# A change to a kernel

A Trainium2 kernel in raw Bass. Each change is traced through the code before it is run; then its result is given, and at the end why.

## The inputs

From the reference program:

~~~python
kernel_name = 'mk_gnn_ffn_d4_gnn_r32_3b1894'
~~~

The reference program's inputs, by name, type and shape:

~~~text
x: float32 [256, 768]
src: int32 [8192]
dst: int32 [8192]
edge_type_34: int32 [8192]
L0_gnn_W1: float32 [768, 6144]
L0_gnn_a_src1: float32 [8, 768]
L0_gnn_a_dst1: float32 [8, 768]
L0_gnn_b1: float32 [6144]
L0_gnn_W2: float32 [6144, 768]
L0_gnn_a_src2: float32 [1, 768]
L0_gnn_a_dst2: float32 [1, 768]
L0_gnn_b2: float32 [768]
L0_ffn_fc1_w: float32 [96, 768]
L0_ffn_fc1_b: float32 [96]
L0_ffn_fc2_w: float32 [768, 96]
L0_ffn_fc2_b: float32 [768]
L0_ffn_gate_pair: float32 [6, 2, 768]
L0_ffn_atom_in_w: float32 [5, 96, 768]
L0_ffn_atom_in_b: float32 [5, 96]
L0_ffn_atom_out_w: float32 [5, 768, 96]
L0_ffn_atom_out_b: float32 [5, 768]
L0_ffn_balance_bias: float32 [6, 2]
L1_gnn_W1: float32 [768, 6144]
L1_gnn_a_src1: float32 [8, 768]
L1_gnn_a_dst1: float32 [8, 768]
L1_gnn_b1: float32 [6144]
L1_gnn_W2: float32 [6144, 768]
L1_gnn_a_src2: float32 [1, 768]
L1_gnn_a_dst2: float32 [1, 768]
L1_gnn_b2: float32 [768]
L1_ffn_W1: float32 [512, 768]
L1_ffn_b1: float32 [512]
L1_ffn_W2: float32 [768, 512]
L1_ffn_b2: float32 [768]
L1_ffn_Wo: float32 [768, 768]
L1_ffn_bo: float32 [768]
L1_ffn_gamma: float32 [768]
L1_ffn_beta: float32 [768]
L2_gnn_W: float32 [768, 768]
L2_gnn_b: float32 [768]
L2_ffn_router_w: float32 [768, 8]
L2_ffn_router_b: float32 [8]
L2_ffn_w1: float32 [8, 768, 64]
L2_ffn_w2: float32 [8, 768, 64]
L2_ffn_w3: float32 [8, 64, 768]
L3_gnn_W_rel: float32 [34, 768, 768]
L3_gnn_W_root: float32 [768, 768]
L3_gnn_b_rgcn: float32 [768]
L3_gnn_W_gcn: float32 [768, 768]
L3_gnn_b_gcn: float32 [768]
L3_ffn_Wr: float32 [768, 8]
L3_ffn_br: float32 [8]
L3_ffn_W1: float32 [8, 768, 96]
L3_ffn_b1: float32 [8, 96]
L3_ffn_W2: float32 [8, 96, 768]
L3_ffn_b2: float32 [8, 768]
L3_ffn_ln_g: float32 [768]
L3_ffn_ln_b: float32 [768]
~~~

## The kernel

This version passes the check below. Parts that the changes do not touch are left out, as marked.

~~~python
from contextlib import ExitStack, contextmanager
import numpy as np
import concourse.bass as bass
from concourse import mybir
FP32 = mybir.dt.float32
BF16 = mybir.dt.bfloat16
FP32R = mybir.dt.float32r
INT32 = mybir.dt.int32
UINT32 = mybir.dt.uint32
ALU = mybir.AluOpType
ACT = mybir.ActivationFunctionType
AX = mybir.AxisListType
P = 128
N = 256
M = N // P
D = 768
K = D // P
E = 8192
ET = E // P
G = 4
RING = 3
HEADS = 8
# ... lines 23 to 30 left out
NCLS, ATOMS, FH = 6, 5, 96
INNER = 512
# ... lines 33 to 35 left out
CLASS_COLS = ATOMS * FH + 2 * NCLS
class Steps:
    def __init__(self, eng, sem):
        self.eng, self.sem, self.base, self.n = eng, sem, 0, 0
# ... lines 40 to 44 left out
    def loop(self, first, last, each):
        before = self.n
        with self.eng.Fori(first, last) as i:
            self.base, self.n = (i - first) * each + before, 0
            yield i
            assert self.n == each, self.n
        self.base, self.n = 0, before + (last - first) * each
def gnn_ffn_kernel(nc, t):
    ctx = ExitStack()
    with ctx:
        def sb(name, shape, dt=FP32):
            return ctx.enter_context(nc.sbuf_tensor(name, shape, dt))
        def sem(name):
            return ctx.enter_context(nc.semaphore(name))
        w_in = sb("w_in", [P, 2, 3, D])
        w_hi = sb("w_hi", [P, 2, K, D], FP32R)
        w_lo = sb("w_lo", [P, 2, K, D], FP32R)
        x_sb = sb("x_sb", [P, M, D])
        xT_hi = sb("xT_hi", [P, K, N], FP32R)
        xT_lo = sb("xT_lo", [P, K, N], FP32R)
        h_hi = sb("h_hi", [P, M, D], FP32R)
        h_lo = sb("h_lo", [P, M, D], FP32R)
        hid_hi = sb("hid_hi", [P, K, N], FP32R)
        hid_lo = sb("hid_lo", [P, K, N], FP32R)
        z_b = sb("z_b", [P, K, N])
        h_sb = z_b[:, :, :].rearrange("p (m a) n -> p m (a n)", m=M)
        neg_b = sb("neg_b", [P, K, N])
        xn = neg_b[:, :, :].rearrange("p (m a) n -> p m (a n)", m=M)
        b1_head = sb("b1_head", [P, K])
# ... lines 74 to 83 stand in the diff
        ones = sb("ones", [P, P])
        tril = sb("tril", [P, P])
        zero = sb("zero", [P, 512], BF16)
# ... lines 87 to 104 left out
        cnt = sb("cnt", [P, 2, M, N])
# ... lines 106 to 109 left out
        scal = sb("scal", [P, 4])
        scores_b = sb("scores_b", [P, 2, M, N])
# ... lines 112 to 115 left out
        aT_hi = sb("aT_hi", [P, M, N], FP32R)
        aT_lo = sb("aT_lo", [P, M, N], FP32R)
# ... lines 118 to 123 left out
        gp = hbias_bc[0:2 * NCLS, :]
        gnorm = sb("gnorm", [2 * NCLS, 1])
        gdiag = sb("gdiag", [2 * NCLS, 2 * NCLS])
        gsel = sb("gsel", [NCLS, 2, NCLS])
# ... lines 128 to 136 stand in the diff
        rb = sb("rb", [P, 8])
        lg = sb("lg", [P, 16, M, 8])
        outb = spare[:, 0:D].bitcast(BF16).rearrange("p (m n) -> p m n", m=M)
        deg = sb("deg", [P, M])
# ... lines 141 to 159 left out
        bank = [ctx.enter_context(nc.psum_tensor(f"bank{i}", [P, 512], FP32)) for i in range(8)]
# ... lines 161 to 165 left out
        w_high = [sem("w_high_0"), sem("w_high_1")]
        w_low = [sem("w_low_0"), sem("w_low_1")]
# ... lines 168 to 173 stand in the diff
        dve_step, pool_step, act_step = sem("dve_step"), sem("pool_step"), sem("act_step")
        consts = sem("consts")
# ... lines 176 to 180 left out
        e_cntT, e_deg, e_std, e_dinv = sem("e_cntT"), sem("e_deg"), sem("e_std"), sem("e_dinv")
        e_cntT_high, e_cntT_low = sem("e_cntT_high"), sem("e_cntT_low")
        seeded = sem("seeded")
        ln_var, ln_std, ln_xn, ln_t, ln_high, ln_low = [sem("ln_" + s) for s in ("var", "std", "xn", "t", "high", "low")]
        h_mm, h_kept, h_high, h_low = sem("h_mm"), sem("h_kept"), sem("h_high"), sem("h_low")
        scored, src_row, masked, exped, normed = [sem(s) for s in ("scored", "src_row", "masked", "exped", "normed")]
        aT_mm, aT_high, aT_low = sem("aT_mm"), sem("aT_high"), sem("aT_low")
        hid_high, hid_low = sem("hid_high"), sem("hid_low")
        att_mm, z_kept, z_neg, z_exp, elu = sem("att_mm"), sem("z_kept"), sem("z_neg"), sem("z_exp"), sem("elu")
        sum_mm, att2_mm, out_ready = sem("sum_mm"), sem("att2_mm"), sem("out_ready")
# ... lines 191 to 194 left out
        gp_diag, gp_turned, gp_high, gp_low = sem("gp_diag"), sem("gp_turned"), sem("gp_high"), sem("gp_low")
# ... lines 196 to 202 left out
        C_GAT, C_FFN0, C_FFN1, C_GCN2, C_FFN2, C_ROOT, C_REL, C_GCN3, C_FFN3 = (0, 20), 18, 38, 41, 42, 45, 46, 81, 82
        def nth(c):
            return c - 1 if c < C_GAT[1] else c - 3
        NTH_GAT = (0, 18)
        def half_of(c):
            return c % 2
        SHAPES = {C_FFN0: (P, (3, 3), (ATOMS + 1) * FH), C_FFN0 + 1: (FH + 1, (3, 3), D), C_FFN1: (P, (3, 3), INNER),
                  C_FFN1 + 1: (P, (3, 1), D), C_FFN2: (P, (3, 3), INNER), C_FFN2 + 1: (P, (3, 3), INNER),
                  C_FFN2 + 2: (P, (3, 1), D), C_FFN3 + 1: (HID3 + 1, (3, 3), D), C_FFN3 + 2: (HID3 + 1, (1, 1), D)}
        WHOLE = (P, (3, 3), D)
# ... lines 213 to 220 left out
        NODE_BANKS = [[(3, 0, 512, 0), (5, 0, 256, 512)], [(6, 0, 512, 0), (7, 0, 256, 512)]]
        SUM_BANKS = [[(0, 0, 512, 0), (2, 0, 256, 512)], [(1, 0, 512, 0), (2, 256, 512, 512)]]
        TURNED = [((2, 3), (1, 4)), ((0, 1), (4, 2)), ((0, 1), (2, 4)), ((0, 1), (2, 4)), ((2, 4), (6, 7)), ((0, 1), (4, 3)), ((1, 4), (6, 7))]
        PIECES = ((0, 512), (512, D))
# ... lines 225 to 230 left out
        SUMMED = [(0, SUM_BANKS[0][1]), (1, SUM_BANKS[1][1]), (0, SUM_BANKS[0][0]), (1, SUM_BANKS[1][0])]
# ... lines 232 to 301 left out
        def _(pool):
# ... lines 303 to 334 left out
            def add(b, g):
                pool.wait_ge(e_added, b * (16 * G) + (16 * g + 16))
# ... lines 337 to 340 left out
            def batch(b):
                index(b)
                for g in range(G):
                    add(b, g)
            pool.wait_ge(consts, NCONST)
            step(pool.tensor_copy(dump_i[:, :], pcol[:, :]))
            pool.wait_ge(cleared, 16 * 4)
# ... lines 348 to 355 stand in the diff
            n = nth(C_REL + REL)
            for p in range(2):
                pool.wait_ge(w_high[p], n)
                pool.wait_ge(w_low[p], n)
                for k in range(3):
                    pool.indirect_dma_start(
                        out=w_in[:, p, k, :], out_offset=None, in_=t["L3_gnn_W_rel"],
                        in_offset=bass.IndirectOffsetOnAxis(ap=xrow_i[:, 3 * p + k:3 * p + k + 1], axis=0)).then_inc(w_gathered[p], 16)
                if p == 0:
                    pool.wait_ge(e_added, 16 * ET + 16)
# ... lines 366 to 371 left out
        def _(pe):
            def mm(out, lhsT, rhs, start=True, stop=True, **kw):
                return pe.matmul(out, lhsT, rhs, start=start, stop=stop, **kw)
            def mm3(outs, lhsT, start, stop, **kw):
                for a in range(2):
                    for out, rhs in outs:
                        for b in range(2 - a):
                            last = mm(out, lhsT[a], rhs[b], start and a + b == 0, stop and a == 1, **kw)
                return last
            def part(hi, lo, *idx):
                return hi[idx], lo[idx]
# ... lines 383 to 387 left out
            def seed(banks):
                for b in banks:
                    last = mm(bank[b][:, :], zero[:, 0:P], zero[:, :], True, False, skip_group_check=True)
                return last
            def idle(b, n):
                for _ in range(n):
                    mm(bank[b][:, :], zero[:, 0:P], zero[:, :])
# ... lines 395 to 419 left out
            def nodes(m, banks, lhs, rhs, ready=lambda k: None):
                n = len(lhs)
                for k in range(n):
                    ready(k)
                    last = mm3([(bank[b][:, c0:c1], rhs(k, o, o + c1 - c0)) for (b, c0, c1, o) in banks[m]],
                               lhs[k], k == 0, k == n - 1)
                return last
            def node_tile(hi, lo, m, ks):
                return [(hi[:, k, m * P:(m + 1) * P], lo[:, k, m * P:(m + 1) * P]) for k in range(ks)]
            def of_w(half, rows_=P):
                return lambda k, c0, c1: (w_hi[0:rows_, half, k, c0:c1], w_lo[0:rows_, half, k, c0:c1])
            def of_h(sm, c0, c1):
                return h_hi[:, sm, c0:c1], h_lo[:, sm, c0:c1]
            def spread(u):
                pe.wait_ge(scored, u + 1)
                for m in range(M):
                    last = mm(bank[7][:, m * P:(m + 1) * P], scal[:, m:m + 1].to_broadcast([P, P]), ident[:, :])
                last.then_inc(src_row, 1)
            def turn(u):
                pe.wait_ge(normed, u + 1)
                for sm in range(M):
# ... lines 441 to 449 stand in the diff
                    if m == 0 and k % 3 == 0:
                        pe.wait_ge(w_low[k // 3], n + 1)
# ... lines 452 to 470 left out
                def up_second(steps):
                    for m, k in steps:
                        if k == 0:
                            pe.wait_ge(h_high, 9 * layer * 4 + 2 * m + 2)
                        if k == 3:
                            pe.wait_ge(w_low[1], n0 + 3)
# ... lines 477 to 479 left out
                def down(h, n, i0, i1):
                    for i in range(i0, i1):
                        m, k = i // K, i % K
                        if m == 0 and k % 2 == 0:
                            pe.wait_ge(hid_low, (h + HEADS * layer) * 3 + (k // 2 + 1))
                        if m == 0 and k % 3 == 0:
                            pe.wait_ge(w_low[k // 3], n + 1)
                        last = mm3([(bank[b][:, c0_:c1], of_w(0)(k, o, o + c1 - c0_)) for (b, c0_, c1, o) in SUM_BANKS[m]],
                                   part(hid_hi, hid_lo, slice(0, P), k, slice(m * P, (m + 1) * P)), False,
# ... lines 489 to 513 stand in the diff
                            for sm in range(M):
                                last = mm3([(bank[b][:, (k % 2) * N:(k % 2 + 1) * N], part(aT_hi, aT_lo, slice(0, P), sm))],
                                           of_h(sm, k * P, (k + 1) * P), sm == 0, sm == M - 1)
                        last.then_inc(att_mm, 1)
                def rest_of_second():
# ... lines 519 to 523 left out
                    spread(1 + 9 * layer)
# ... lines 525 to 531 stand in the diff
                    spread(h + 9 * layer)
# ... lines 533 to 539 stand in the diff
                else:
                    second = [(m, k) for m in range(M) for k in range(K)]
# ... lines 542 to 548 left out
                turn(9 * layer)
# ... lines 550 to 556 stand in the diff
                attend((0, 1, 2))
                up_second(second[before_sum:])
                pe.wait_ge(z_kept, 3 * HEADS * layer + 3)
                seed((0, 1, 2))
                rest_of_second()
# ... lines 562 to 583 stand in the diff
            turn_tile(0, 1)
            seed((0,) * 12)
            def count_batch(b):
# ... lines 587 to 589 left out
                for g in range(G):
                    for m in range(M):
                        last = mm(bank[m][:, 0:N + REL], all_dst[:, b % RING, g, m * P:(m + 1) * P], all_src[:, b % RING, g, :],
                                  False, False, skip_group_check=True)
                last.then_inc(e_used, 1)
            def count(step_of):
# ... lines 596 to 611 left out
                for m in range(M):
# ... lines 613 to 621 stand in the diff
                    pe.wait_ge(ln_low, 4 + k // 3 + 1)
# ... lines 623 to 811 left out
            nodes(0, NODE_BANKS, hidden(0), w_out, hidden_low).then_inc(w_used, 1)
            for j, mark in enumerate((f_mm[3], w_used)):
                nodes(0, [[(6 + j, 0, HALF, j * HALF)]], hidden(1), w_out).then_inc(mark, 1)
        @block.scalar
        def _(act):
            act.dma_start(bias_bc[:, :], t["L0_gnn_b2"].partition_broadcast(P)).then_inc(ld_bias, 16)
# ... lines 818 to 824 stand in the diff
            def row_bc(out, dram, mark):
                act.dma_start(out, dram.partition_broadcast(P)).then_inc(mark, 16)
            def load_heads(layer, h):
                for j, a in enumerate(("a_src1", "a_dst1")):
                    row_bc(a_bc[:, j, :], t[f"L{layer}_gnn_{a}"][bass.ds(h, 1), :].rearrange("a n -> (a n)"), ld_a)
            def load_key(b):
                act.wait_ge(b_same, b)
# ... lines 832 to 838 stand in the diff
            def high(n, free, half, shape=WHOLE, parts=(0, 1), loaded=None):
                rows_, tiles, cols = shape
                act.wait_ge(w_used, free)
                for p in parts:
                    act.wait_ge(w_full[p], (n if loaded is None else loaded) * 16)
# ... lines 844 to 847 left out
            def high_chunk(c, parts=(0, 1)):
                high(nth(c), used(c - 2), half_of(c), SHAPES.get(c, WHOLE), parts, nth(c) - (1 if c > C_REL + REL else 0))
            deviations = [0]
            def deviation(*tiles):
                for m in tiles:
                    deviations[0] += 1
                    act.wait_ge(ln_var, deviations[0])
                    keep(std[:, m:m + 1], mv[:, m, 1:2], ln_std, ACT.Sqrt, bias=LN_EPS)
            def evict_tile(i, m):
                for half in range(2):
                    act.wait_ge(ln_t, 4 * i + 2 * m + half + 1)
                    keep(turned_half(xT_hi, m, half), turned_bank(i, m, half), ln_high)
            def tile_by_tile(i):
                for m in range(M):
                    deviation(m)
                    evict_tile(i, m)
# ... lines 864 to 866 left out
            def attend(u, ahead):
                act.wait_ge(masked, u + 1)
                for m in range(M):
                    keep(prob[:, m, :], leaky[:, m, :], exped, ACT.Exp, bias=small[:, m:m + 1])
                ahead()
                act.wait_ge(aT_mm, u + 1)
                keep(flat(aT_hi[:, :, :]), bank[7][:, :], aT_high)
            def gat(layer, after):
                c0, n0, b0 = C_GAT[layer], NTH_GAT[layer], layer * HEADS
                def head(h, ahead, first_head=False, second_head=False, last_head=False):
                    u = h + 9 * layer
                    for m in range(0 if layer or not first_head else M, M):
                        if m == 0:
                            act.wait_ge(h_mm, h + (HEADS * layer + 1))
                        else:
                            act.wait_ge(w_used, h * 2 + used(c0))
                        keep_tile(m, h_sb, h_kept)
# ... lines 884 to 889 stand in the diff
                        high(n0 + 3, c0 + 4, 0, parts=(0,))
                    attend(u, ahead)
                    if not first_head:
# ... lines 893 to 898 stand in the diff
                    else:
# ... lines 900 to 929 left out
                    elif not first_head:
# ... lines 931 to 955 stand in the diff
            high(1, 1, 0)
# ... lines 957 to 961 left out
            act.dma_start(key_rows.rearrange("b (g n) -> (b g) n", g=G), key_t[:, :]).then_inc(key_put, 16)
# ... lines 963 to 980 left out
            keep(ramp_sum[:, 1, :], bank[1][:, 0:N], e_kept)
# ... lines 982 to 989 stand in the diff
            act.wait_ge(f_dve[0], 1)
# ... lines 991 to 1000 left out
            act.wait_ge(w_used, used(C_FFN0))
# ... lines 1002 to 1018 left out
            deviation(0)
# ... lines 1020 to 1025 stand in the diff
            row_bc(bias_bc[:, :], t["L2_gnn_b"], ld_bias)
            for c in range(INNER // P):
                act.wait_ge(*((f_mm[1], 1) if c < 2 else (w_used, used(C_FFN1))))
# ... lines 1029 to 1032 left out
            for c in range(K):
                act.wait_ge(*((f_mm[1], 2 + c // 2) if c < 4 else (w_used, used(C_FFN1 + 1))))
# ... lines 1035 to 1141 left out
        def _(dve):
            step = Steps(dve, dve_step)
            add_, mul, mx = ALU.add, ALU.mult, ALU.max
            def tt(out, a, b, op):
                return dve.tensor_tensor(out, a, b, op)
            def ts(out, a, s1, op0, s2=None, op1=None):
                return dve.tensor_scalar(out, a, s1, s2, op0, op1) if op1 is not None else dve.tensor_scalar(out, a, s1, None, op0)
            def dot(out, a, b, acc, op0=mul, op1=add_):
                return dve.tensor_tensor_reduce(out=out, in0=a, in1=b, scale=1.0, scalar=0.0, op0=op0, op1=op1, accum_out=acc)
            def low_of(out, whole, high_, mark):
                tt(out, whole, high_.bitcast(FP32), ALU.subtract).then_inc(mark, 1)
            def low(n, half, shape=WHOLE, parts=(0, 1)):
                rows_, tiles, cols = shape
                for p in parts:
                    dve.wait_ge(w_high[p], n + 1)
                    low_of(w_lo[0:rows_, half, 3 * p:3 * p + tiles[p], 0:cols], w_in[0:rows_, p, 0:tiles[p], 0:cols],
                           w_hi[0:rows_, half, 3 * p:3 * p + tiles[p], 0:cols], w_low[p])
            def low_chunk(c, parts=(0, 1)):
                low(nth(c), half_of(c), SHAPES.get(c, WHOLE), parts)
# ... lines 1161 to 1175 left out
            def scaled(m, before=0):
                dve.wait_ge(ln_std, moments_taken[0] - before)
                step(dve.reciprocal(rstd[:, m:m + 1], std[:, m:m + 1]))
                ts(xn[:, m, :], x_sb[:, m, :], mv[:, m, 0:1], ALU.subtract, rstd[:, m:m + 1], mul).then_inc(ln_xn, 1)
# ... lines 1180 to 1183 left out
                step(ts(xn[:, m, :], x_sb[:, m, :], mv[:, m, 0:1], ALU.subtract, rstd[:, m:m + 1], mul))
            def low_tile(i, m):
# ... lines 1186 to 1191 stand in the diff
                    last = tt(x_sb[:, m, :], x_sb[:, m, :], bias_bc[:, :], add_)
                step(last)
            def boundary(i, stream, bias=None, after_first=lambda: None, before_last=lambda: None, both=False):
# ... lines 1195 to 1205 left out
                    scaled(1)
                before_last()
# ... lines 1208 to 1241 stand in the diff
                step(last)
                if layer == 1:
                    step(ts(small[:, 2:4], small[:, 2:4], 1e-16, add_))
                step(dve.reciprocal(small[:, 4:6], small[:, 2:4]))
# ... lines 1246 to 1254 stand in the diff
                    last = dve.tensor_scalar(same[:, g, :], key_row[:, g, :], key[:, bass.ds(b * G + g, 1)], None, ALU.is_equal)
                last.then_inc(b_same, 1)
                dve.wait_ge(b_same, b + 1)
                dve.wait_ge(b_taken, b + 1)
                for g in range(G):
                    last = dot(same_w[:, g, :], same[:, g, :], tril[:, :], first[:, g:g + 1])
                step(last)
                ts(again[:, :], first[:, :], DUPLICATE, ALU.is_ge).then_inc(b_first, 1)
            def gat(layer):
                c0, n0 = C_GAT[layer], NTH_GAT[layer]
                step(ts(flat(mask[:, :, :]), flat(cnt[:, layer, :, :]), 0.0, ALU.is_equal, NONE, mul))
                def head(h, first_head=False, second_head=False, last_head=False):
                    b = h + HEADS * layer
                    step(dve.tensor_copy(b1_head[:, :], b1c[:, layer, bass.ds(h * K, K)]))
                    if first_head:
                        ahead = second_count if layer == 0 else lambda: None
                    elif second_head:
                        def ahead():
                            pass
                    else:
                        def ahead():
                            low(h * 2 + (n0 + 2), 1, parts=(0,))
                    def first_down():
                        low(n0 + 3, 0, parts=(1,))
                    scores(h + 9 * layer, layer, ahead, begun=first_head and layer == 0,
                           meanwhile=first_down if second_head else lambda: None)
# ... lines 1281 to 1286 stand in the diff
                        low(n0 + 3, 0, parts=(0,))
                    a = (h + HEADS * layer) * 3
                    def negative(j):
                        dve.wait_ge(z_kept, a + (j + 1))
                        ts(flat(neg_b[:, 2 * j:2 * j + 2, :]), flat(z_b[:, 2 * j:2 * j + 2, :]), 0.0, ALU.min).then_inc(z_neg, 1)
                    def unit(j):
                        dve.wait_ge(z_exp, a + (j + 1))
                        dve.scalar_tensor_tensor(flat(neg_b[:, 2 * j:2 * j + 2, :]), flat(neg_b[:, 2 * j:2 * j + 2, :]), -1.0,
                                                 flat(z_b[:, 2 * j:2 * j + 2, :]), add_, mx).then_inc(elu, 1)
                    def remainder(j):
                        dve.wait_ge(hid_high, a + (j + 1))
# ... lines 1298 to 1303 stand in the diff
                        unit(1)
                        remainder(0)
# ... lines 1306 to 1318 stand in the diff
                        low(h * 2 + (n0 + 3), 0)
# ... lines 1320 to 1322 left out
                head(1, second_head=True)
# ... lines 1324 to 1345 stand in the diff
                    last = tt(x_sb[:, m, o:o + c1 - c0], x_sb[:, m, o:o + c1 - c0], bank[b][:, c0:c1], add_)
# ... lines 1347 to 1356 left out
            dve.scalar_tensor_tensor(key[:, :], key[:, :], float(N), edge_f[:, 1, :], mul, add_).then_inc(key_made, 1)
# ... lines 1358 to 1375 left out
            first_out = scores_b[:, :, :, :].rearrange("p a m n -> p (a m n)")[:, 0:D]
# ... lines 1377 to 1387 stand in the diff
            dve.tensor_copy(rdeg[:, 0, :], bank[0][:, N:N + REL]).then_inc(e_mask, 1)
# ... lines 1389 to 1391 left out
            step(tt(ramp_step[:, :, 2:N + 1], ramp_sum[:, :, 1:N], ramp_sum[:, :, 0:N - 1], ALU.subtract))
# ... lines 1393 to 1400 stand in the diff
            step(last)
# ... lines 1402 to 1404 left out
            def own(ap):
                return tt(gsel[:, :, :], ap.rearrange("p (c r) -> p r c", r=2), diag, mul)
# ... lines 1407 to 1420 stand in the diff
            step(ts(gate[:, 12:15], gate[:, 8:11], 1e-12, mx))
# ... lines 1422 to 1428 left out
            tt(gate[:, 22:23], gate[:, 20:21], gate[:, 21:22], ALU.subtract).then_inc(f_dve[0], 1)
            step(tt(gate[:, 30:31], gate[:, 20:21], gate[:, 21:22], ALU.is_ge))
            ts(gate[:, 31:32], gate[:, 30:31], -1.0, mul, 1.0, add_)
            dve.wait_ge(f_act[0], 2 + ATOMS)
# ... lines 1433 to 1483 left out
            for j in range(2):
                dve.wait_ge(f_act[1], 4 * j + 4)
                low_of(hid_lo[:, 2 * j:2 * j + 2, :], z_b[:, 2 * j:2 * j + 2, :], hid_hi[:, 2 * j:2 * j + 2, :], f_dve[1])
# ... lines 1487 to 1492 stand in the diff
            for m in range(M):
# ... lines 1494 to 1766 left out
~~~

## The check

Each version is built for the chip and then run in the instruction-level simulator with its race detector on. The run must end, and the outputs must be finite and agree with the reference within bounds. A version can fail by a data race, a semaphore race, a deadlock, NaN or inf, wrong values, a read of memory that it has not written, or a refusal by the build. The simulator fills memory that was never written with NaN and refuses most reads of bytes that still belong to an earlier tile.

## Change 1, to the kernel above

~~~diff
--- before.py
+++ after.py
@@ -74,10 +74,15 @@
         spare = sb("spare", [P, RING * G * (N + REL) // 2])
         junk = spare[:, 0:D]
         ge = spare[:, 0:M * EXP3 * (HID3 + 1)].rearrange("p (m e h) -> p m e h", m=M, e=EXP3)
+        part_sum = spare[:, 0:M * D].rearrange("p (m n) -> p m n", m=M)
         a_bc = sb("a_bc", [P, 2, D])
+        last_a = sb("last_a", [P, 2, D])
+        last_wa = sb("last_wa", [P, 2 * K])
+        last_sum = sb("last_sum", [P, 2])
         gamma_bc, beta_bc = a_bc[:, 0, :], a_bc[:, 1, :]
         bias_bc = sb("bias_bc", [P, D])
         hbias_bc = sb("hbias_bc", [P, D])
+        last_w = hbias_bc
         b1c = sb("b1c", [P, 2, HEADS * K])
         sbias = sb("sbias", [P, 16])
         ident = sb("ident", [P, P])
@@ -128,9 +133,9 @@
         bb = sb("bb", [NCLS, 2])
         gate = sb("gate", [NCLS, 40])
         wdiag = sb("wdiag", [NCLS, 2, NCLS])
-        atoms = sb("atoms", [NCLS, CLASS_COLS])
+        atoms = spare[0:NCLS, D:D + CLASS_COLS]
         hat = sb("hat", [FH + 1, ATOMS * NCLS])
-        zt = spare[0:FH + 1, D:D + ATOMS * P]
+        zt = scores_b[0:FH + 1, :, :, :].rearrange("p a m n -> p (a m n)")[:, 0:ATOMS * P]
         rw = sb("rw", [P, K * 8])
         rw_hi = sb("rw_hi", [P, K * 8], FP32R)
         rw_lo = sb("rw_lo", [P, K * 8], FP32R)
@@ -168,6 +173,7 @@
         w_used = sem("w_used")
         ld_x, ld_edge, ld_const = sem("ld_x"), sem("ld_edge"), sem("ld_const")
         ld_a, ld_bias = sem("ld_a"), sem("ld_bias")
+        ld_last_a, ld_last_w, last_low = sem("ld_last_a"), sem("ld_last_w"), sem("last_low")
         ld_mid, ld_gate = sem("ld_mid"), sem("ld_gate")
         ld_ct = [sem("ld_ct0"), sem("ld_ct1")]
         zeroed, cleared = sem("zeroed"), sem("cleared")
@@ -348,8 +354,20 @@
             pool.indirect_dma_start(
                 out=cells, out_offset=bass.IndirectOffsetOnAxis(ap=dump_i[:, :], axis=0),
                 in_=zrow[:, 0:1], in_offset=None, compute_op=ALU.add).then_inc(e_added, 16)
-            with step.loop(0, ET // G, 3) as b:
+            def low(c):
+                rows_, tiles, cols = SHAPES[c]
+                for p in range(2):
+                    pool.wait_ge(w_high[p], nth(c) + 1)
+                    pool.tensor_tensor(w_lo[0:rows_, half_of(c), 3 * p:3 * p + tiles[p], 0:cols], w_in[0:rows_, p, 0:tiles[p], 0:cols],
+                                       w_hi[0:rows_, half_of(c), 3 * p:3 * p + tiles[p], 0:cols].bitcast(FP32),
+                                       ALU.subtract).then_inc(w_low[p], 1)
+            with step.loop(0, HEADS - 1, 3) as b:
                 batch(b)
+            low(C_FFN0)
+            with step.loop(HEADS - 1, 2 * HEADS - 1, 3) as b:
+                batch(b)
+            low(C_FFN1)
+            batch(2 * HEADS - 1)
             pool.wait_ge(x_rows, 1)
             pool.tensor_copy(xrow_i[:, :], xrow_f[:, :]).then_inc(x_ready, 1)
             pool.wait_ge(x_ready, 1)
@@ -441,9 +459,9 @@
                     for m in range(M):
                         last = pe.transpose(bank[7][:, sm * N + m * P:sm * N + (m + 1) * P], alpha[:, m, sm * P:(sm + 1) * P], ident[:, :])
                 last.then_inc(aT_mm, 1)
-            def parts_kept(u):
-                pe.wait_ge(aT_low, u + 1)
-                pe.wait_ge(h_low, u * 2 + 2)
+            def parts_kept(layer, h):
+                pe.wait_ge(aT_low, h + 9 * layer + 1)
+                pe.wait_ge(h_low, (h + HEADS * layer) * 2 + 2)
             def gat(layer, between=None):
                 c0, n0, b0 = C_GAT[layer], NTH_GAT[layer], layer * HEADS
                 def step_of(m, banks, k, n, half, first=False):
@@ -489,25 +507,47 @@
                                    False, skip_group_check=True)
                     if i1 == M * K:
                         last.then_inc(w_used, 1)
+                def last_source(k):
+                    if k % 2 == 0:
+                        pe.wait_ge(elu, (HEADS - 1 + HEADS * layer) * 3 + k // 2 + 1)
+                    mm(bank[7][:, 0:N], last_wa[:, 2 * k:2 * k + 1].to_broadcast([P, P]), neg_b[:, k, :], False, False, skip_group_check=True)
+                    for m in range(M):
+                        mm(bank[7][:, N + m:N + m + 1], neg_b[:, k, m * P:(m + 1) * P], last_wa[:, 2 * k + 1:2 * k + 2],
+                           False, k == K - 1, skip_group_check=True)
+                def last_spread():
+                    pe.wait_ge(scored, HEADS + 9 * layer + 1)
+                    for m in range(M):
+                        last = mm(bank[7][:, m * P:(m + 1) * P], scal[:, m:m + 1].to_broadcast([P, P]), ident[:, :],
+                                  False, True, skip_group_check=True)
+                    last.then_inc(src_row, 1)
                 def down_last(h, n):
-                    for _ in range(8):
-                        mm(bank[1][:, :], zero[:, 0:P], zero[:, :], False, False, skip_group_check=True)
+                    seed((7,))
+                    for k in range(4):
+                        last_source(k)
                     weights(n)
-                    for j in range(3):
-                        pe.wait_ge(hid_low, (h + HEADS * layer) * 3 + j + 1)
-                        if j == 1:
-                            continue
-                        for m, (b, c0_, c1, o) in SUMMED:
-                            for k in ((0, 1) if j == 0 else (2, 3, 4, 5)):
-                                last = mm3([(bank[b][:, c0_:c1], of_w(1)(k, o, o + c1 - c0_))],
-                                           part(hid_hi, hid_lo, slice(0, P), k, slice(m * P, (m + 1) * P)), False,
-                                           k == K - 1, skip_group_check=True)
-                            if j == 0:
-                                continue
-                            if b == 1:
-                                last.then_inc(w_used, 2)
-                            elif (b, m) != (2, 0):
-                                last.then_inc(sum_mm, 1)
+                    pe.wait_ge(h_kept, (HEADS + 9 * layer) * 4 + 4)
+                    def piece(i, ks):
+                        m, (b, c0_, c1, o) = SUMMED[i]
+                        for k in ks:
+                            last = mm3([(bank[b][:, c0_:c1], of_w(1)(k, o, o + c1 - c0_))],
+                                       part(hid_hi, hid_lo, slice(0, P), k, slice(m * P, (m + 1) * P)), False,
+                                       k == K - 1, skip_group_check=True)
+                        return last
+                    pe.wait_ge(hid_low, (h + HEADS * layer) * 3 + 1)
+                    piece(0, (0, 1))
+                    piece(1, (0, 1))
+                    for k in (4, 5):
+                        last_source(k)
+                    piece(2, (0, 1))
+                    piece(3, (0, 1))
+                    last_spread()
+                    pe.wait_ge(hid_low, (h + HEADS * layer) * 3 + 3)
+                    piece(0, (2, 3, 4, 5))
+                    piece(1, (2, 3, 4, 5)).then_inc(sum_mm, 1)
+                    piece(2, (2, 3, 4, 5)).then_inc(sum_mm, 1)
+                    piece(3, (2, 3, 4))
+                    turn(HEADS + 9 * layer)
+                    piece(3, (5,)).then_inc(w_used, 2)
                 def attend(banks=(5, 3, 4)):
                     for j, b in enumerate(banks):
                         for k in (2 * j, 2 * j + 1):
@@ -525,7 +565,7 @@
                     first_down(6, 10)
                     turn(1 + 9 * layer)
                     first_down(10, 12)
-                    parts_kept(1 + 9 * layer)
+                    parts_kept(layer, 1)
                     attend()
                 def rest_of(h):
                     down(h - 1, h * 2 + (n0 + 1), 0, 3)
@@ -533,7 +573,7 @@
                     down(h - 1, h * 2 + (n0 + 1), 3, 9)
                     turn(h + 9 * layer)
                     down(h - 1, h * 2 + (n0 + 1), 9, M * K)
-                    parts_kept(h + 9 * layer)
+                    parts_kept(layer, h)
                     attend()
                 if layer == 0:
                     second = [(m, k) for k0 in (0, 3) for m in range(M) for k in range(k0, k0 + 3)]
@@ -550,7 +590,7 @@
                 up_second(second[before_turn:before_sum])
                 if layer == 0:
                     idle(2, 3)
-                parts_kept(9 * layer)
+                parts_kept(layer, 0)
                 if layer == 0:
                     pe.wait_ge(e_mask, 1)
                     pe.wait_ge(e_kept, 2)
@@ -562,22 +602,23 @@
                 with pe.Fori(2, HEADS) as h:
                     up(h, h * 2 + n0)
                     rest_of(h)
-                down_last(HEADS - 1, n0 + 2 * HEADS)
-                idle(4, 4)
-                spread(HEADS + 9 * layer)
                 if layer == 0:
                     pe.wait_ge(ld_gate, 16)
                     for k in range(K):
-                        pe.transpose(bank[4][:, k * 2 * NCLS:(k + 1) * 2 * NCLS], gp[:, k * P:(k + 1) * P], ident[0:2 * NCLS, 0:2 * NCLS])
+                        last = pe.transpose(bank[6][:, k * 2 * NCLS:(k + 1) * 2 * NCLS], gp[:, k * P:(k + 1) * P], ident[0:2 * NCLS, 0:2 * NCLS])
+                    last.then_inc(gp_turned, 1)
+                else:
+                    idle(6, 2)
+                down_last(HEADS - 1, n0 + 2 * HEADS)
+                pe.wait_ge(aT_low, HEADS + 9 * layer + 1)
+                for m in range(M):
+                    if layer == 0 and m == 1:
+                        pe.wait_ge(gp_low, 1)
+                    nodes(m, NODE_BANKS, [part(aT_hi, aT_lo, slice(0, P), sm, slice(m * P, (m + 1) * P)) for sm in range(M)],
+                          of_h, lambda sm: pe.wait_ge(last_low, 4 * layer + 3 + sm)).then_inc(att2_mm, 1)
+                if layer == 0:
                     pe.wait_ge(gp_diag, 1)
-                    mm(bank[4][0:NCLS, K * 2 * NCLS:(K + 1) * 2 * NCLS], ones[0:2 * NCLS, 0:NCLS], gdiag[:, :]).then_inc(gp_turned, 1)
-                idle(3, 18 if layer == 0 else 20)
-                pe.wait_ge(h_high, (HEADS + 9 * layer) * 4 + 4)
-                turn(HEADS + 9 * layer)
-                parts_kept(HEADS + 9 * layer)
-                for m in range(M):
-                    nodes(m, NODE_BANKS, [part(aT_hi, aT_lo, slice(0, P), sm, slice(m * P, (m + 1) * P)) for sm in range(M)],
-                          of_h).then_inc(att2_mm, 1)
+                    mm(bank[4][0:NCLS, 0:2 * NCLS], ones[0:2 * NCLS, 0:NCLS], gdiag[:, :]).then_inc(gp_turned, 1)
             pe.wait_ge(consts, NCONST)
             seed((0,)).then_inc(e_used, RING)
             turn_tile(0, 0)
@@ -613,9 +654,8 @@
                     last = mm(bank[m][:, :], zero[:, 0:P], zero[:, :], False, True, skip_group_check=True)
                 last.then_inc(e_cnt, 1)
             gat(0, count)
-            pe.wait_ge(gp_low, 2)
             turn_tile(1, 0, 4)
-            idle(4, 2)
+            idle(2, 2)
             chunk(C_FFN0)
             for k in range(K):
                 if k % 3 == 0:
@@ -818,7 +858,6 @@
             act.dma_start(b1c[:, 0, :], t["L0_gnn_b1"]).then_inc(ld_const, 16)
             act.dma_start(b1c[:, 1, :], t["L1_gnn_b1"]).then_inc(ld_const, 16)
             act.dma_start(bb[:, :], t["L0_ffn_balance_bias"]).then_inc(ld_const, 16)
-            act.dma_start(gp, t["L0_ffn_gate_pair"].rearrange("c r n -> (c r) n")).then_inc(ld_gate, 16)
             act.dma_start(sbias[0:FH, 0:ATOMS + 1], t["ffn0_bias"]).then_inc(ld_const, 16)
             act.dma_start(sbias[:, 6:10], t["L1_ffn_b1"]).then_inc(ld_const, 16)
             act.dma_start(sbias[:, 10:16], t["L1_ffn_b2"]).then_inc(ld_const, 16)
@@ -832,7 +871,9 @@
                 act.dma_start(flat(key_row[:, :, :]), key_rows[bass.ds(b, 1), :].rearrange("a n -> (a n)").partition_broadcast(P)).then_inc(ld_key, 16)
             def load_last(layer):
                 for j, a in enumerate(("a_src2", "a_dst2")):
-                    row_bc(a_bc[:, j, :], t[f"L{layer}_gnn_{a}"][0, :], ld_a)
+                    row_bc(last_a[:, j, :], t[f"L{layer}_gnn_{a}"][0, :], ld_last_a)
+            def load_last_w(layer, h):
+                act.dma_start(last_w[:, :], t[f"L{layer}_gnn_W2"][bass.ds((HEADS - 1) * D + (h - 1) * P, P), :]).then_inc(ld_last_w, 16)
             def keep(out, ps, mark, func=ACT.Copy, **kw):
                 act.activation(out, ps, func, **kw).then_inc(mark, 1)
             odd_rows = [0, 0]
@@ -884,6 +925,8 @@
                         keep_tile(m, h_hi, h_high)
                     if second_head and layer == 0:
                         high(n0 + 3, c0 + 4, 0, parts=(1,))
+                    if second_head and layer == 1:
+                        load_key(HEADS)
                     if not first_head:
                         high(h * 2 + (n0 + 2), h * 2 + (c0 + 3), 1, parts=(0,))
                     elif layer == 1:
@@ -893,6 +936,11 @@
                         high(h * 2 + (n0 + 2), h * 2 + (c0 + 3), 1, parts=(1,))
                         if second_head:
                             load_key(1 + HEADS * layer)
+                        if last_head:
+                            act.wait_ge(w_used, c0 + 18)
+                            for m in range(M):
+                                for (b, c0_, c1, o) in SUM_BANKS[m]:
+                                    keep(part_sum[:, m, o:o + c1 - c0_], bank[b][:, c0_:c1], h_kept)
                     elif layer == 0:
                         high(n0 + 2, 1, 1, parts=(1,))
                         high(n0 + 3, c0 + 4, 0, parts=(0,))
@@ -931,25 +979,36 @@
                         high(h * 2 + (n0 + 3), h * 2 + (c0 + 4), 0)
                 def tables(h):
                     load_heads(layer, h + 1)
-                    load_key(h + HEADS * layer)
+                    load_last_w(layer, h)
+                    if h is not second:
+                        load_key(h + HEADS * layer)
                 def last_tables():
-                    load_last(layer)
                     load_key(HEADS - 1 + HEADS * layer)
-                head(0, (lambda: load_heads(layer, 1)) if layer == 0 else (lambda: tables(0)), first_head=True)
-                head(1, lambda: load_heads(layer, 2), second_head=True)
+                    if layer == 0:
+                        act.dma_start(gp, t["L0_ffn_gate_pair"].rearrange("c r n -> (c r) n")).then_inc(ld_gate, 16)
+                second = 1
+                head(0, lambda: load_heads(layer, 1), first_head=True)
+                head(1, lambda: tables(second), second_head=True)
                 with act.Fori(2, HEADS - 1) as h:
                     head(h, lambda: tables(h))
                 head(HEADS - 1, last_tables, last_head=True)
-                for i, (m, (b, c0_, c1, o)) in enumerate(SUMMED):
+                def sum_high(i):
+                    m, (b, c0_, c1, o) = SUMMED[i]
                     act.wait_ge(*((w_used, used(c0 + 17)) if b == 1 else (sum_mm, 2 * layer + max(i, 1))))
-                    for out, mark in ((h_sb, h_kept), (h_hi, h_high)):
-                        keep(out[:, m, o:o + c1 - c0_], bank[b][:, c0_:c1], mark)
+                    keep(h_hi[:, m, o:o + c1 - c0_], bank[b][:, c0_:c1], h_high)
+                u = HEADS + 9 * layer
                 if layer == 0:
                     act.wait_ge(gp_turned, 1)
                     keep(w_hi[:, 0, :, FFN0_COLS:FFN0_COLS + 2 * NCLS],
-                         bank[4][:, 0:K * 2 * NCLS].rearrange("p (k c) -> p k c", k=K), gp_high)
-                attend(HEADS + 9 * layer, after)
-                high_chunk(c0 + 19)
+                         bank[6][:, 0:K * 2 * NCLS].rearrange("p (k c) -> p k c", k=K), gp_high)
+                sum_high(0)
+                sum_high(1)
+                def third_and_after():
+                    after()
+                    sum_high(2)
+                attend(u, third_and_after)
+                sum_high(3)
+                high_chunk(c0 + 19, parts=(0,))
             deviation(0, 1)
             evict_tile(0, 0)
             evict_tile(0, 1)
@@ -982,8 +1041,16 @@
             keep(rdeg[:, 1, :], bank[1][:, N:N + REL], e_kept)
             act.wait_ge(key_put, 16)
             act.dma_start(flat(key_row[:, :, :]), key_rows[0, :].partition_broadcast(P)).then_inc(ld_key, 16)
-            gat(0, lambda: load_heads(1, 0))
-            tile_by_tile(1)
+            def next_layer():
+                load_heads(1, 0)
+                load_last(1)
+            load_last(0)
+            gat(0, next_layer)
+            deviation(0)
+            evict_tile(1, 0)
+            deviation(1)
+            high_chunk(C_FFN0 + 1, parts=(1,))
+            evict_tile(1, 1)
             row_bc(bias_bc[:, :], t["L1_gnn_b2"], ld_bias)
             act.wait_ge(e_deg, 1)
             keep(sd[:, :], deg[:, :], e_std, ACT.Sqrt)
@@ -1020,6 +1087,7 @@
             deviation(1)
             evict_tile(3, 0)
             evict_tile(3, 1)
+            high_chunk(C_FFN1 + 1, parts=(1,))
             row_bc(hbias_bc[:, :], t["L1_ffn_bo"], ld_mid)
             row_bc(gamma_bc[:, :], t["L1_ffn_gamma"], ld_mid)
             row_bc(beta_bc[:, :], t["L1_ffn_beta"], ld_mid)
@@ -1186,6 +1254,8 @@
                 for half in range(2):
                     dve.wait_ge(ln_high, 4 * i + 2 * m + half + 1)
                     low_of(turned_half(xT_lo, m, half), turned_bank(i, m, half), turned_half(xT_hi, m, half), ln_low)
+            def biased_tile(m):
+                step(tt(x_sb[:, m, :], x_sb[:, m, :], bias_bc[:, :], add_))
             def biased(bias):
                 dve.wait_ge(ld_bias, 16 * (bias + 1))
                 for m in range(M):
@@ -1208,34 +1278,28 @@
                 low_tile(i, 1)
                 if bias is not None:
                     biased(bias)
-            def tile_kept(u, m, mark, together=False):
-                dve.wait_ge(mark, u * 4 + (m + 3 if together else 2 * m + 2))
-            def tile_dots(u, m, out, together=False):
-                dve.wait_ge(ld_a, u * 32 + 32)
+            def tile_kept(u, m, mark):
+                dve.wait_ge(mark, u * 4 + (2 * m + 2))
+            def tile_dots(u, layer, m, out):
+                dve.wait_ge(ld_a, (u - layer) * 32 + 32)
                 for j in range(2):
-                    tile_kept(u, m, h_kept, together)
+                    tile_kept(u, m, h_kept)
                     last = dot(out, h_sb[:, m, :], a_bc[:, j, :], scal[:, 2 * j + m:2 * j + m + 1])
                     if (j, m) == (0, 1):
                         last.then_inc(scored, 1)
                         dve.wait_ge(scored, u + 1)
                     else:
                         step(last)
-            def tile_low(u, m, together=False):
-                tile_kept(u, m, h_high, together)
+            def tile_low(u, m):
+                tile_kept(u, m, h_high)
                 low_of(h_lo[:, m, :], h_sb[:, m, :], h_hi[:, m, :], h_low)
-            def scores(u, layer, ahead, together=False, begun=False, meanwhile=lambda: None):
-                if not begun:
-                    for m in range(M):
-                        tile_dots(u, m, junk[:, :], together)
-                    tile_low(u, 0, together)
-                meanwhile()
-                dve.wait_ge(src_row, u + 1)
+            def softmax(u, layer, meanwhile):
                 for m in range(M):
                     last = dve.scalar_tensor_tensor(score[:, m, :], bank[7][:, 0:N], scal[:, 2 + m:3 + m], mask[:, m, :], add_, add_)
                 step(last)
                 step(dve.scalar_tensor_tensor(flat(leaky[:, :, :]), flat(score[:, :, :]), 0.2, flat(score[:, :, :]), mul, mx))
                 dve.tensor_reduce(small[:, 0:M], leaky[:, :, :], AX.X, mx, negate=True).then_inc(masked, 1)
-                tile_low(u, 1, together)
+                meanwhile()
                 for m in range(M):
                     dve.wait_ge(exped, u * 2 + m + 1)
                     last = dot(score[:, m, :], prob[:, m, :], cnt[:, layer, m, :], small[:, 2 + m:3 + m])
@@ -1246,9 +1310,49 @@
                 for m in range(M):
                     last = ts(alpha[:, m, :], score[:, m, :], small[:, 4 + m:5 + m], mul)
                 last.then_inc(normed, 1)
-                ahead()
+            def turned_low(u):
                 dve.wait_ge(aT_high, u + 1)
                 low_of(flat(aT_lo[:, :, :]), bank[7][:, :], flat(aT_hi[:, :, :]), aT_low)
+            def scores(u, layer, ahead, begun=False, meanwhile=lambda: None):
+                if not begun:
+                    for m in range(M):
+                        tile_dots(u, layer, m, junk[:, :])
+                    tile_low(u, 0)
+                meanwhile()
+                dve.wait_ge(src_row, u + 1)
+                softmax(u, layer, lambda: tile_low(u, 1))
+                ahead()
+                turned_low(u)
+            def last_scores(layer, ahead):
+                u = HEADS + 9 * layer
+                trash = scores_b[:, :, :, :].rearrange("p a m n -> p (a m n)")[:, 0:D]
+                def sum_low(i):
+                    m, (b, c0, c1, o) = SUMMED[i]
+                    dve.wait_ge(h_high, u * 4 + i + 1)
+                    low_of(h_lo[:, m, o:o + c1 - c0], bank[b][:, c0:c1], h_hi[:, m, o:o + c1 - c0], last_low)
+                def first_pieces():
+                    sum_low(0)
+                    sum_low(1)
+                dve.wait_ge(h_kept, u * 4 + 4)
+                for j in range(2):
+                    for m in range(M):
+                        last = dot(trash, part_sum[:, m, :], last_a[:, j, :], scal[:, 2 * j + m:2 * j + m + 1])
+                        if (j, m) == (0, 1):
+                            last.then_inc(scored, 1)
+                            dve.wait_ge(scored, u + 1)
+                        else:
+                            step(last)
+                dve.wait_ge(src_row, u + 1)
+                step(tt(scal[:, 2:4], scal[:, 2:4], bank[7][:, N:N + M], add_))
+                softmax(u, layer, first_pieces)
+                sum_low(2)
+                ahead()
+                turned_low(u)
+                sum_low(3)
+            def last_weights(layer, h, j):
+                if j == 0:
+                    dve.wait_ge(ld_last_w, h * 16 + (HEADS - 2) * 16 * layer)
+                dot(spare[:, j * D:(j + 1) * D], last_w[:, :], last_a[:, j, :], last_sum[:, j:j + 1])
             def batch_firsts(b):
                 dve.wait_ge(ld_key, b * 16 + 16)
                 for g in range(G):
@@ -1281,6 +1385,9 @@
                     if second_head:
                         batch_firsts(b - 1)
                         low(h * 2 + (n0 + 2), 1, parts=(0,))
+                    if last_head:
+                        dve.wait_ge(ld_bias, 16 * (layer + 1))
+                        biased_tile(0)
                     if not first_head or layer == 0:
                         low(h * 2 + (n0 + 2), 1, parts=(1,))
                     if first_head:
@@ -1298,6 +1405,8 @@
                         low_of(hid_lo[:, 2 * j:2 * j + 2, :], neg_b[:, 2 * j:2 * j + 2, :], hid_hi[:, 2 * j:2 * j + 2, :], hid_low)
                     if first_head or last_head:
                         negative(0)
+                        if last_head:
+                            biased_tile(1)
                         negative(1)
                         unit(0)
                         negative(2)
@@ -1306,13 +1415,17 @@
                         unit(2)
                         remainder(1)
                         remainder(2)
-                        if last_head:
-                            batch_firsts(b)
+                        if first_head and layer == 1:
+                            batch_firsts(HEADS - 1)
                     else:
-                        for stage in (negative, unit):
-                            for j in range(3):
-                                stage(j)
+                        for j in range(3):
+                            negative(j)
+                            if j < 2:
+                                last_weights(layer, h, j)
+                        for j in range(3):
+                            unit(j)
                         batch_firsts(b)
+                        dve.tensor_copy(last_wa[:, bass.ds((h - 1) * 2, 2)], last_sum[:, :])
                         for j in range(3):
                             remainder(j)
                     if not first_head and not last_head:
@@ -1324,22 +1437,21 @@
                 with step.loop(2, HEADS - 1, 9 + layer) as h:
                     head(h)
                 head(HEADS - 1, last_head=True)
-                low_chunk(c0 + 18)
-                biased(layer)
+                last_scores(layer, pairs if layer == 0 else lambda: None)
                 if layer == 0:
-                    dve.wait_ge(ld_gate, 16)
                     step(dot(junk[0:2 * NCLS, :], gp, gp, gnorm[:, 0:1]))
                     ts(gdiag[:, :], ident[0:2 * NCLS, 0:2 * NCLS], gnorm[:, 0:1], mul).then_inc(gp_diag, 1)
-                    dve.tensor_reduce(deg[:, :], cnt[:, 0, :, :], AX.X, add_).then_inc(e_deg, 1)
-                scores(HEADS + 9 * layer, layer, pairs if layer == 0 else lambda: None, together=True)
                 def stream(m, parts):
                     dve.wait_ge(att2_mm, 2 * layer + m + 1)
                     return to_stream(m, parts)
                 if layer == 0:
-                    boundary(1, stream, after_first=squares, before_last=lambda: low_chunk(c0 + 19, parts=(0,)))
+                    boundary(1, stream, after_first=squares, before_last=degrees)
                 else:
                     boundary(3, stream, both=True)
                     low_chunk(c0 + 19, parts=(0,))
+            def degrees():
+                low_chunk(C_FFN0 + 1, parts=(0,))
+                dve.tensor_reduce(deg[:, :], cnt[:, 0, :, :], AX.X, add_).then_inc(e_deg, 1)
             def to_stream(m, parts):
                 for j in parts:
                     b, c0, c1, o = NODE_BANKS[m][j]
@@ -1377,11 +1489,11 @@
             for b in range(1, ET // G):
                 hot(b, range(ACT_RAMPS, G))
                 if b == 7:
-                    tile_dots(0, 0, first_out)
+                    tile_dots(0, 0, 0, first_out)
                     tile_low(0, 0)
                 if b == 11:
                     low(2, 1, parts=(0,))
-            tile_dots(0, 1, first_out)
+            tile_dots(0, 0, 1, first_out)
             dve.wait_ge(e_cnt, 1)
             dve.tensor_copy(ramp_sum[:, 0, :], bank[0][:, 0:N])
             dve.memset(ramp_step[:, :, 0:1], 0.0)
@@ -1393,8 +1505,7 @@
             def counted(layer):
                 return tt(cnt[:, layer, :, :], ramp_step[:, :, 1:N + 1], ramp_step[:, :, 0:N], ALU.subtract)
             def second_count():
-                counted(1)
-                step(dve.memset(zt, 0.0))
+                step(counted(1))
             step(counted(0))
             for m in range(M):
                 last = tt(cnt[:, 0, m, m * P:(m + 1) * P], cnt[:, 0, m, m * P:(m + 1) * P], ident[:, :], add_)
@@ -1407,14 +1518,15 @@
             def pairs():
                 new = slice(FFN0_COLS, FFN0_COLS + 2 * NCLS)
                 dve.wait_ge(gp_high, 1)
-                low_of(w_lo[:, 0, :, new], bank[4][:, 0:K * 2 * NCLS].rearrange("p (k c) -> p k c", k=K), w_hi[:, 0, :, new], gp_low)
-                own(bank[4][0:NCLS, K * 2 * NCLS:(K + 1) * 2 * NCLS]).then_inc(gp_low, 1)
-                dve.wait_ge(gp_low, 2)
-                step(dve.tensor_reduce(gate[:, 1:3], gsel[:, :, :], AX.X, add_))
+                low_of(w_lo[:, 0, :, new], bank[6][:, 0:K * 2 * NCLS].rearrange("p (k c) -> p k c", k=K), w_hi[:, 0, :, new], gp_low)
             def squares():
                 dve.wait_ge(ln_xn, 2 * 1 + 1)
+                dve.wait_ge(gp_turned, 2)
+                step(own(bank[4][0:NCLS, 0:2 * NCLS]))
+                step(dve.tensor_reduce(gate[:, 1:3], gsel[:, :, :], AX.X, add_))
                 dot(junk[0:NCLS, :], cls, cls, gate[:, 0:1]).then_inc(f_dve[0], 1)
             gat(0)
+            dve.memset(zt, 0.0)
             step(dve.memset(hrow[FH:FH + 1, :], 1.0))
             dve.wait_ge(ld_const, 16 * 6)
             dve.wait_ge(f_act[0], 1)
@@ -1487,6 +1599,7 @@
             dve.wait_ge(ld_mid, LD_MID[1])
             plus_beta()
             low_chunk(C_FFN1 + 2)
+            batch_firsts(2 * HEADS - 1)
             step(ts(flat(rsel[:, :, :]), flat(rdeg[:, :, :]), EXACT, ALU.is_gt))
             step(ts(flat(rinv[:, :, :]), flat(rdeg[:, :, :]), 1.0, mx))
             step(dve.reciprocal(flat(rinv[:, :, :]), flat(rinv[:, :, :])))
~~~

### Trace

1. The hunks, in order.
   - Buffers: `part_sum` (view of `spare`, columns 0:1536); new `last_a` [P,2,768], `last_wa` [P,12], `last_sum` [P,2]; `last_w` names `hbias_bc`.
   - `atoms` moves to `spare` columns 768 to 1260; `zt` moves to `scores_b`.
   - Semaphores: `ld_last_a`, `ld_last_w`, `last_low`.
   - Pool: `low(C_FFN0)` and `low(C_FFN1)` write `w_lo` and increment `w_low`; the batch loop splits 7 / 8 / 1.
   - PE: `parts_kept(layer, h)`, `last_source`, `last_spread`, a new `down_last` (banks 0, 1, 2, 7), gate transposes into bank 6, `att2_mm` behind `last_low`, idle banks changed.
   - ACT: `gp` load moved; `load_last` fills `last_a`; `load_last_w`; `part_sum` copies; `sum_high`; `next_layer`; parts of chunks 19 and 39 moved.
   - DVE: `biased_tile`, `ld_a` count `(u - layer) * 32 + 32`, `softmax`, `last_scores`, `last_weights`, `batch_firsts` moved, `low_chunk(c0 + 18)` dropped, `degrees`, `pairs`, `squares`, `zt` memset moved.

2. `ld_a` count. Layer 0 loads head 1 in head 0's `ahead`, then `tables(h)` for h = 1..6 loads heads 2..7; head 0's load precedes them. That is 8 loads of 32. Layer 1 head 0 has u = 9, so the wait is (9-1)*32+32 = 288 = 9 loads, the ninth being `load_heads(1, 0)` in `next_layer`. The former ninth load, `load_last`, no longer increments `ld_a`. The counts agree.

3. `ld_last_w` count. `tables(h)` runs for h = 1..6, so there are 6 loads of 16 per layer. The wait is `h * 16 + (HEADS - 2) * 16 * layer`: head 1 gives 16, head 4 gives 64, head 6 gives 96, layer 1 head 1 gives 112. Each equals every load issued so far. Can load h+1 overwrite `last_w` while head h's dots read it? It is issued after `act.wait_ge(masked, u + 1)` of head h+1, and that reduce follows the head-h dots on DVE's strict FIFO, with `step` waits in between. This closes for `last_w`.

4. `last_a`. Written by ACT DMAs: `row_bc(last_a[:, j, :], ..., ld_last_a)`, twice per call, so 32 per layer. `load_last(0)` stands just before `gat(0, next_layer)`; `load_last(1)` is in `next_layer`.
   First reader, layer 0, head 1: `last_weights(layer, h, j)` executes `dot(spare[...], last_w[:, :], last_a[:, j, :], ...)`. The wait before it is `dve.wait_ge(ld_last_w, 16)`, which covers only the `last_w` transfer.
   Who waits on `ld_last_a`? The name is new, so any wait has to be an added line. The added lines create it and increment it; none waits for it. `last_scores` waits only `h_kept`, `scored`, `src_row` and, through `step`, `dve_step` around its dots on `last_a`.

5. Does another edge order the transfer before the dot? `last_w` and `last_a` are both loaded through ACT's queue, `last_a` first. The Trainium skill, page "DMA: Bandwidth & Descriptors", states that completion is not FIFO per issuing engine, and that the ordering a kernel author has is the completion semaphore reaching its full increment. The two transfers also differ in shape, a broadcast row against a 128-partition tile, so a full count on `ld_last_w` is no promise about `last_a`.
   ACT's later waits do not help: ACT issues the DMA and goes on; its later increments (`exped`, `h_kept`) mark activations, not the DMA. `ld_a` is filled by other DMAs. The removed version had these loads increment `ld_a`, on which `tile_dots` waited; that wait went with the old `scores` path. So the write of `last_a` and the DVE read in head 1 have no ordering. In layer 1 the same gap also lets the old layer's rows be read.

6. The reverse direction: may `load_last(1)` overwrite while DVE still reads layer 0's rows? It is issued in `third_and_after`, after `act.wait_ge(masked, 9)`; the `last_scores` dots precede that reduce and each is followed by `step` or a `scored` wait. This direction is ordered.

7. `w_low` from two engines. Pool's `low(C_FFN0)` waits `w_high[p]` at nth(18)+1 = 18 and increments `w_low[p]`. DVE's `degrees` calls `low_chunk(C_FFN0 + 1, parts=(0,))`, which waits `w_high[0]` at 19 and increments the same `w_low[0]`. PE's wait for chunk 18 is `chunk(C_FFN0)`, on `w_low[p]` at nth(18)+1 = 18.
   Is Pool's increment ordered before DVE's? `w_high[0]` = 19 comes from ACT's `high_chunk(c0 + 19, parts=(0,))`, which waits `w_used` and not Pool. Pool reaches its `low` only after batches 0..6, whose `add` waits on scatter DMAs. The layer-0 DVE batches are 0 (head 1) and 1..6, and none printed waits for an event after Pool's `low`. No printed edge orders them, so DVE's increment could make 18 while Pool's `w_lo` is unfinished. Part of `boundary` is left out, so this stands as a second, later suspicion.

8. Pool's operands: SBUF only, `tensor_tensor` with a 4-byte output, the same slices as DVE's `low`. No PSUM is touched, so the GpSimd rule is kept.

9. `down_last` in bank 7. `seed((7,))` opens the bank; `last_source` adds with start False into columns 0:256 and 256:258; `last_spread` adds `scal` on top after `scored`. DVE's bank-7 reads wait on `src_row`, incremented by the last spread matmul. Head 7's earlier read of bank 7 by `turned_low` must precede the seed; PE's `parts_kept(layer, 7)` waits `aT_low`, incremented by that very read. Closed.

10. `part_sum`. ACT waits `w_used`, copies four pieces and raises `h_kept` by 4; PE waits `(HEADS + 9 * layer) * 4 + 4`, i.e. 36 in layer 0: 8 heads × 4 plus 4. Layer 1 gives 72: 36 + 32 + 4. Both agree if `keep_tile` gives 2 per tile, as `tile_kept`'s counts require. PE resumes into banks 0, 1, 2 only after these copies, so those banks do not collide.

11. `last_low`: sums 0, 1, 2, 3 give four per layer; PE waits 4*layer + 3 before sm = 0 and + 4 before sm = 1. SUMMED orders pieces m0, m1, m0, m1, so at 3 both m0 pieces are done. Closed. The loader of `atoms` in `spare` is in lines left out and is not judged.

12. Weighing. The unordered pair on `last_a` (ACT DMA write, DVE dot read) stems from a semaphore never waited on, exists on every schedule, and is met in layer 0, head 1. The `w_low` question comes later, at the end of layer 0. The forecast is a data race on `last_a`, with the `w_low` semaphore race second.

Verdict before the run: it fails with a data race (chance of passing: 8 in 100).

### Result

The version failed with a data race.

~~~text
PsumBankConflict: PSUM bank conflict (core 0): DVE READ(bank2) and the earlier Activation READ(bank2) both use PSUM bank 2, partitions 0-31, and nothing orders them: the earlier instruction is Activation instruction #320 and engine DVE is only synchronized with Activation instructions through #319.
Prior Instruction I-4282 : ACT Activation wait:S[sum_mm]>=1 out=[dt.float32r@h_hi_set+1280:[[1536, 128], [1, 256]]] in=[dt.float32@bank2_set+256:[[512, 128], [1, 256]], 0, 1, 0] func=ActivationFunctionType.Copy  update:S[h_high]++1
Current Instruction I-5581 : DVE TensorTensor wait:S[h_high]>=33 out=[dt.float32r@h_lo_set+512:[[1536, 128], [1, 256]]] in=[dt.float32@bank2_set:[[512, 128], [1, 256]], dt.float32@h_hi_set+512:[[1536, 128], [1, 256]]] op=AluOpType.subtract  update:S[last_low]++1
~~~

## Trying a fix

DVE's `sum_low(0)` reads bank 2, columns 0:256, after `h_high` >= 33 (8 * 4 + 0 + 1). Activation's `sum_high(1)`, the prior instruction, reads bank 2, columns 256:512, and raises `h_high` from 33 to 34. Both halves of bank 2 belong to `SUMMED` pieces 0 and 1, and both activations wait for `sum_mm` >= 1, so the second may run beside DVE's first subtract. Disjoint columns do not help: the rule goes by bank and quadrant. The added wait `u * 4 + i + 1` in `sum_low` set it off. DVE must wait until both bank 2 copies are done: 34 for piece 0 too in layer 0, and 70 in layer 1. Pieces 2 and 3 have banks 0 and 1 to themselves, so their counts stay. The wait is the place, since reordering the activations would leave the bank shared.

~~~diff
--- before.py
+++ after.py
@@ -1329,5 +1329,5 @@
                 def sum_low(i):
                     m, (b, c0, c1, o) = SUMMED[i]
-                    dve.wait_ge(h_high, u * 4 + i + 1)
+                    dve.wait_ge(h_high, u * 4 + max(i, 1) + 1)
                     low_of(h_lo[:, m, o:o + c1 - c0], bank[b][:, c0:c1], h_hi[:, m, o:o + c1 - c0], last_low)
                 def first_pieces():
~~~

Piece 0 now waits for 34 in layer 0 and 70 in layer 1, so Activation has left bank 2. No cycle arises: `sum_high(1)` stands before `attend` and needs only `sum_mm`, which PE raises without DVE's subtracts. `last_low` still counts four a layer. The remaining risk is a fault further on, such as `atoms` in `spare`, whose loader is left out. The `last_a` dots run before the reported place and were not stopped; the pass is likely. Chance of passing: 77 in 100.

The patched version passed the check.

The pass confirms that holding DVE's first subtract until `h_high` 34 removes the reported conflict; no further fault showed. The patched version was not run on a chip. It cures the fault and gives up only the overlap of that subtract with `sum_high(1)`. The forecast's "needs only `sum_mm`" is too narrow: in layer 0 Activation first waits for `gp_turned` 1, which PE raises before `down_last`, so no cycle arises.

## Why change 1 failed

The rule that decides is the PSUM page's and the message's: two engines may not use one bank and quadrant at once. Before the change, `tile_low` subtracted from `h_sb` in SBUF, so VectorE's subtract did not read these banks. The Trainium skill measured ScalarE-read with VectorE-read, disjoint columns included, raising `PSUM_COLLISION` with mostly wrong data. A chip would be harmed whenever the reads overlap; not run.

The trace in hindsight. The data race came by another cause than the one named. The deciding miss is step 11, which takes the `SUMMED` pieces by tile and count and never compares their banks; step 10's closing covers only PE against the `part_sum` copies.
Step 12 is not borne out: "met in layer 0, head 1". The checker passed those dots and stopped after the last head.
No printed line waits on `ld_last_a`, as step 4 says, and the patched version keeps those lines. Step 5 leaves out half of the DMA page's rule: an engine's semaphore increment lands only after every earlier write from that engine. Both transfers have 128 partitions outermost, so both likely use all 16 engines, and then the full `ld_last_w` count does cover the earlier `last_a` rows. The missing wait is thus likely no fault on a chip either (not run).
Step 7's `w_low` doubt is not borne out by the check: the patched version has the same lines. Step 7 says chunk 19's `high_chunk` waits `w_used` and not Pool, and leaves out that `high` also waits on `w_full[p]`. `w_in` holds one chunk per part, so chunk 19's load has to follow Pool's read of chunk 18, which would order the two increments; the load and its own wait are in lines left out. The line that issues step 2's first load is among those left out.

To carry over. When a change splits an evacuation so that ScalarE and VectorE each read pieces piece by piece, list the bank of every piece: a wait counted per piece does not separate two pieces that share a bank and quadrant, even reads of disjoint columns.
